# A change to a kernel

A Trainium2 kernel in raw Bass. Each change is traced through the code before it is run; then its result is given, and at the end why.

## The inputs

The reference program's inputs, by name, type and shape:

~~~text
x: float32 [1, 256, 512]
ctx_512: float32 [1, 4096, 128]
L0_xattn_Wq: float32 [2048, 512]
L0_xattn_w_kc_q: float32 [16, 128, 384]
L0_xattn_w_kc_kv: float32 [16, 128, 128]
L0_xattn_W_qr: float32 [16, 384, 64]
L0_xattn_W_kr: float32 [16, 128, 64]
L0_xattn_Wo: float32 [512, 2048]
L0_attn_Wqa: float32 [512, 128]
L0_attn_Wqb: float32 [128, 1536]
L0_attn_Wkva: float32 [512, 192]
L0_attn_Wkvb: float32 [128, 1024]
L0_attn_Wo: float32 [512, 512]
L0_ffn_router_w: float32 [32, 512]
L0_ffn_e_bias: float32 [32]
L0_ffn_W_gate: float32 [32, 512, 256]
L0_ffn_W_up: float32 [32, 512, 256]
L0_ffn_W_down: float32 [32, 256, 512]
L0_ffn_shared_gate: float32 [512, 512]
L0_ffn_shared_up: float32 [512, 512]
L0_ffn_shared_down: float32 [512, 512]
~~~

## The kernel

This version passes the check below. Parts that the changes do not touch are left out, as marked.

~~~python
from contextlib import ExitStack
import numpy as np
import concourse.bass as bass
from concourse import mybir
F32 = mybir.dt.float32
BF16 = mybir.dt.bfloat16
ACT = mybir.ActivationFunctionType
ALU = mybir.AluOpType
AX = mybir.AxisListType
P = 128
T = 256
TT = T // P
D = 512
DC = D // P
L = 4096
LT = L // P
H = 16
NPAIR = H // 2
K = 128
CQ = 384
R = 64
GROUP = 4
SLOTS = 2 * LT // GROUP
HALF = SLOTS // 2
VW = 2 * K + 1
NH2 = 16
PE2, NOPE = 64, 32
QW = PE2 + NOPE
V2 = 32
E = 32
FI = 256
FC = FI // P
CAP = 10
SLOT = 32
GE = P // SLOT
NG = E // GE
W_GU = DC * 2 * FI
W_EXP = W_GU + FC * D
RING = 11
RING_LOW = 8
QK_BUFS, SM_BUFS = 4, 5
SH_EARLY = 2
XPW = E * CAP + SLOT - CAP
ROUTE_GROUPS, TOP_GROUPS, TOP_EXPERTS, ROUTE_SCALE = 8, 3, 4, 2.5
NEG = -3.0e38
EPS = 1e-5
C_ID, C_MASK, C_EARLY, C_ONES, C_IOTA, C_COS, C_SIN = 0, 128, 512, 640, 768, 784, 1040
C_END = 1296
W_PAIR = DC * 2 * K + (CQ // P) * 2 * K + (CQ // P) * 2 * R
# ... lines 50 to 64 left out
PLAN, AUX = aux_plan()
LAST_KEY = max(n for s in PLAN for n, step in s if step[0] == "k")
LAST_MAX = max(n for s in PLAN for n, step in s if step[0] == "m")
# ... lines 68 to 84 left out
ROPE_AFTER, PER_ROPE = 18, 8
BEFORE = before_loop()
PAIR_BUFS = 6
def wait(eng, sem, value):
    if isinstance(value, int) and value <= 0:
        return
    eng.wait_ge(sem, value)
def wait_apart(eng, sem, value, passed):
    if not isinstance(value, int):
        eng.wait_ge(sem, value)
        eng.sem_inc(passed, 1)
    else:
        wait(eng, sem, value)
def layer(nc, a, out, stage=3):
    with ExitStack() as ctx:
        def sb(name, shape, dt=F32):
            return ctx.enter_context(nc.sbuf_tensor(name, shape, dt))
        def ps(name, cols):
            return ctx.enter_context(nc.psum_tensor(name, [P, cols], F32))
        def sem(name):
            return ctx.enter_context(nc.semaphore(name))
        top = [0]
        arena = sb("arena", [P, 53100])
        def cut(cols, at=None):
            o = top[0] if at is None else at
            if at is None:
                top[0] += cols
            return arena[:, o:o + cols]
        vx = cut(LT * VW // 2).bitcast(BF16).rearrange("p (t w) -> p t w", w=VW)
        kt_hi = cut(L // 2).bitcast(BF16)
        kt_lo = cut(L // 2).bitcast(BF16)
        stage_at = top[0]
# ... lines 117 to 125 left out
        q_at = top[0]
# ... lines 127 to 134 left out
        xnT = cut(DC * T).rearrange("p (c s) -> p c s", c=DC)
        const = cut(C_END)
        w_at = top[0]
# ... lines 138 to 148 left out
        negm = cut(2).bitcast(BF16)
        rsum = cut(2)
        ctx_in = arena[:, k1_at:k1_at + L].rearrange("p (t d) -> p t d", t=LT)
        rope = arena[:, k2_at:k2_at + L].rearrange("p (t c i) -> p t c i", t=LT, c=2)
        kr = arena[:, stage_at:stage_at + 2048].rearrange("p (b t d) -> p b t d", b=2, t=8)
        kr2 = arena[:, stage_at + 2048:stage_at + 4096].rearrange("p (b t d) -> p b t d", b=2, t=8)
        w_pair = arena[:, r_at:r_at + PAIR_BUFS * W_PAIR].rearrange("p (b n) -> p b n", b=PAIR_BUFS)
        wkr_in = arena[:, r_at + PAIR_BUFS * W_PAIR:r_at + PAIR_BUFS * W_PAIR + H * R]
        b_dup = arena[:, r_at + 14080:r_at + 14336].rearrange("p (b n) -> p b n", b=2)
        ctxT = arena[:, q_at + 3072:q_at + 3584].rearrange("p (b n) -> p b n", b=2)
        latT = arena[:, q_at + 3584:q_at + 4096].rearrange("p (b n) -> p b n", b=2)
        w_qb = arena[:, q_at:q_at + 2048].rearrange("p (h w) -> p h w", h=NH2)
        w_kvb = arena[:, q_at + 2048:q_at + 3072]
        w_kb = w_kvb[:, 0:512].rearrange("p (h w) -> p h w", h=NH2)
        w_vb = w_kvb[:, 512:1024]
        qa = arena[:, q_at + 3072:q_at + 3328]
        ckv = arena[:, q_at + 3328:q_at + 3584]
        rope_b = arena[:, q_at + 3584:q_at + 4096].rearrange("p (b n) -> p b n", b=2)
        wa_at = top[0]
        w_a = cut(DC * (P + P + 3 * V2))
        w_qa = w_a[:, 0:512].rearrange("p (c n) -> p c n", c=DC)
        w_kva = w_a[:, 512:1024].rearrange("p (c n) -> p c n", c=DC)
        w_kpe = w_a[:, 1024:1408].rearrange("p (c n) -> p c n", c=DC)
        qhk = arena[:, top[0]:top[0] + 2 * T].rearrange("p (b n) -> p b n", b=2)
        raw = arena[:, top[0]:top[0] + TT * VW].rearrange("p (s w) -> p s w", s=TT)
        wo2 = cut(DC * D).rearrange("p (c n) -> p c n", c=DC)
        high_at = r_at + (RING - RING_LOW) * W_EXP
        qk = arena[:, high_at:high_at + QK_BUFS * 2 * T].rearrange("p (h n) -> p h n", h=QK_BUFS)
        sm = arena[:, high_at + QK_BUFS * 2 * T:high_at + QK_BUFS * 2 * T + SM_BUFS * 3 * P].rearrange("p (h n) -> p h n", h=SM_BUFS)
        pT = arena[:, w_at:w_at + 768].rearrange("p (b n) -> p b n", b=2)
        v2 = arena[:, w_at + 768:w_at + 1792].rearrange("p (s n) -> p s n", s=TT)
        negm2 = arena[:, w_at + 1792:w_at + 1824].rearrange("p (h s) -> p h s", h=NH2)
        sums2 = arena[:, w_at + 1824:w_at + 1856].rearrange("p (s h) -> p s h", h=NH2)
        rsum2 = arena[:, w_at + 1856:w_at + 1888].rearrange("p (s h) -> p s h", h=NH2)
        ring = [arena[:, o:o + W_EXP] for o in [W_EXP * e for e in range(RING_LOW)]
                + [r_at + W_EXP * e for e in range(RING - RING_LOW)]]
        w_router = cut(DC * E).rearrange("p (c e) -> p c e", c=DC)
        bias_e = cut(E)
        sg = arena[:, high_at:high_at + 2048].rearrange("p (c n) -> p c n", c=DC)
# ... lines 188 to 198 left out
        ident = const[:, C_ID:C_ID + P]
        psS = [ps(f"psS{i}", 1024) for i in range(2)]
        psO = [ps(f"psO{i}", 512) for i in range(2)]
        psA = [ps(f"psA{i}", 512) for i in range(2)]
        psE = [psS[0][:, 0:512], psS[0][:, 512:1024]]
        psF = [psS[1][:, 0:512], psS[1][:, 512:1024]]
# ... lines 205 to 220 left out
        qmax_copied = sem("qmax_copied")
        ctx_sum, ctx_done = sem("ctx_sum"), sem("ctx_done")
        ct_mm, ct_copied, lat_mm, lat_copied, o1_mm, x1_done = (
            sem(n) for n in ("ct_mm", "ct_copied", "lat_mm", "lat_copied", "o1_mm", "x1_done"))
        stored = sem("stored")
        ld_wa, ld_wo2, ld_qb, ld_kvb, ld_router, ld_bias = (
            sem(n) for n in ("ld_wa", "ld_wo2", "ld_qb", "ld_kvb", "ld_router", "ld_bias"))
        qa_mm, qa_copied, kpe_mm, kpe_done, kpe_spread, qk_copied, v_mm, v_copied = (
            sem(n) for n in ("qa_mm", "qa_copied", "kpe_mm", "kpe_done", "kpe_spread", "qk_copied", "v_mm", "v_copied"))
        q2_mm, q2_done, s2_mm, s2_max, s2_exp, pT_mm, pT_copied, o2_mm, o2_done, o2T_mm, o2T_copied, x2_mm, x2_done = (
            sem(n) for n in ("q2_mm", "q2_done", "s2_mm", "s2_max", "s2_exp", "pT_mm", "pT_copied", "o2_mm", "o2_done",
                             "o2T_mm", "o2T_copied", "x2_mm", "x2_done"))
        ld_shared = [sem(f"ld_shared{i}") for i in range(3)]
        ld_gu = [sem(f"ld_gu{i}") for i in range(RING)]
        ld_down = [sem(f"ld_down{i}") for i in range(RING)]
        cleared, logit_mm, sig_exp, sel_done, pos_mm, oh_done, ow_done, xp_mm, xp_copied, owT_mm, owT_copied = (
            sem(n) for n in ("cleared", "logit_mm", "sig_exp", "sel_done", "pos_mm", "oh_done", "ow_done", "xp_mm",
                             "xp_copied", "owT_mm", "owT_copied"))
        sh_mm, sh_silu, sh_done, gu_mm, gu_silu, hid_done, hT_mm, hT_copied, y_mm, y_copied, comb_mm, x3_done = (
# ... lines 240 to 244 left out
        def _(sp):
# ... lines 246 to 257 left out
            def copy_keys(q):
                for j in range(2):
                    src = slice(R * j, R * j + R)
                    wait_apart(sp, s_free, q * AUX + LAST_KEY + 1, sp_passed)
                    wait_apart(sp, s_scores, (q - 1) * SLOTS + HALF * (j + 1), sp_passed)
                    sp.dma_start(k1[0:R, j, :], k_hi[src, :]).then_inc(k_copied[j], 16)
                    sp.dma_start(k1[R:2 * R, j, :], k_lo[src, :]).then_inc(k_copied[j], 16)
                    sp.dma_start(k2[0:R, j, :], k_hi[src, :]).then_inc(k_copied[j], 16)
                    sp.dma_start(q1[:, j, :], q1_all[:, bass.ds(q * 2 + j, 1), :].rearrange("p a s -> p (a s)")).then_inc(k_copied[j], 16)
                    sp.dma_start(q2[0:R, j, :], q2_all[0:R, bass.ds(q * 2 + j, 1), :].rearrange("p a s -> p (a s)")).then_inc(k_copied[j], 16)
# ... lines 268 to 271 left out
            sp.wait_ge(qlo_done, H)
            sp.dma_start(w_a, a["w_a"]).then_inc(ld_wa, 16)
            sp.dma_start(w_router, a["w_router"]).then_inc(ld_router, 16)
            sp.dma_start(bias_e, a["e_bias"].partition_broadcast(P)).then_inc(ld_bias, 16)
# ... lines 276 to 279 left out
            sp.wait_ge(s_pv, NPAIR * SLOTS)
            sp.dma_start(w_qb, a["w_qb"]).then_inc(ld_qb, 16)
            sp.dma_start(w_kvb, a["w_kvb"]).then_inc(ld_kvb, 16)
            sp.wait_ge(ctx_done, H)
            sp.dma_start(wo2, a["w_o2"]).then_inc(ld_wo2, 16)
            def load_expert(e, part, done):
                sp.dma_start(ring[e % RING][:, part], a["w_exp"][e][:, part]).then_inc(done[e % RING], 16)
            gate_up, down = slice(0, W_GU), slice(W_GU, W_EXP)
            for e in range(RING):
# ... lines 289 to 291 left out
                load_expert(e, down, ld_down)
            sp.wait_ge(pT_mm, NH2)
            for i, w in enumerate((sg, su)):
                sp.dma_start(w, a["w_shared"][i]).then_inc(ld_shared[i], 16)
# ... lines 296 to 309 left out
        def _(pool):
            for n in range(4):
                if n == 0:
                    pool.wait_ge(ld_ctx, 16)
                    pool.wait_ge(ld_rope, 16)
                wait(pool, kr_done, n - 1)
                t = slice(8 * n, 8 * n + 8)
                for half in range(2):
# ... lines 318 to 320 left out
                    nc.gpsimd.tensor_tensor(kr2[:, n % 2, :, o].rearrange("p t (i e) -> p t i e", e=2),
                                            ctx_in[:, t, i].rearrange("p t (i e) -> p t i e", e=2),
                                            sin, ALU.mult).then_inc(rot_done, 1)
            def bring(q):
                wait_apart(pool, s_aux, (q - 1) * AUX + LAST_MAX + 1, pool_passed)
                h = q * 2
                nc.gpsimd.tensor_copy(q_max, q1_all[:, bass.ds(h, 2), :]).then_inc(qmax_copied, 1)
                nc.gpsimd.tensor_copy(wkr_now[:, 0, :], wkr_hi[:, bass.ds(q * P, P)]).then_inc(qmax_copied, 1)
                nc.gpsimd.tensor_copy(wkr_now[:, 1, :], wkr_lo[:, bass.ds(q * P, P)]).then_inc(qmax_copied, 1)
            pool.wait_ge(qhi_done, 2)
            pool.wait_ge(wkr_split, 2)
            bring(0)
            pool.wait_ge(kr_done, 4)
            pool.wait_ge(qmax_copied, 3)
            one2 = float(np.array([0x3F803F80], np.uint32).view(np.float32)[0])
            nc.gpsimd.memset(arena[R:R + 1, k2_at:k2_at + L], one2).then_inc(ones_done, 1)
            pool.wait_ge(ones_done, 1)
            def normalise(h):
                o = ctx_all[:, :, bass.ds(h, 1), :].rearrange("p s a d -> p (s a) d")
                wait_apart(pool, s_rsum, h + 1, pool_passed)
                nc.gpsimd.tensor_tensor(o, raw[:, :, 0:K], raw[:, :, K + 1:VW], ALU.add).then_inc(ctx_sum, 1)
                wait_apart(pool, ctx_sum, h + 1, pool_passed)
                nc.gpsimd.tensor_tensor(o, o, rsum.unsqueeze(2).to_broadcast([P, TT, K]), ALU.mult).then_inc(ctx_done, 1)
            pool.wait_ge(qhi_done, H)
            bring(1)
            normalise(0)
            with pool.Fori(2, NPAIR) as q:
                bring(q)
                normalise(q * 2 - 3)
                normalise(q * 2 - 2)
            for h in range(H - 3, H):
                normalise(h)
            pool.wait_ge(q2_mm, NH2)
            nc.gpsimd.memset(arena[:, q_at:q_at + 2048], 0.0).then_inc(cleared, 1)
            pool.wait_ge(x2_mm, 1)
            nc.gpsimd.memset(xpT[:, :, E * CAP:XPW], 0.0).then_inc(cleared, 1)
        @block.scalar
        def _(act):
            def std(n):
                act.wait_ge(ln_var, n)
                nc.scalar.activation(mv.rearrange("p (s c) -> p s c", c=4)[:, 0:TT, 2], mv.rearrange("p (s c) -> p s c", c=4)[:, 0:TT, 1], ACT.Sqrt).then_inc(ln_std, 1)
                for s in range(TT):
                    act.wait_ge(ln_tr, TT * (n - 1) + s + 1)
                    nc.scalar.copy(xnT[:, :, P * s:P * s + P], psE[s].rearrange("p (c s) -> p c s", c=DC)).then_inc(ln_T, 1)
            std(1)
            def rope_high(n):
                act.wait_ge(kr_done, n + 1)
                nc.scalar.copy(vx[:, 8 * n:8 * n + 8, 0:K], kr[:, n % 2]).then_inc(vhi_done, 1)
                act.wait_ge(krT_done, n + 1)
                nc.scalar.copy(kt_hi[:, 1024 * n:1024 * n + 1024], psS[0][:, :]).then_inc(kthi_done, 1)
                if n == 0:
                    act.wait_ge(ld_wkr, 16)
                    nc.scalar.copy(wkr_hi, wkr_in).then_inc(wkr_split, 1)
            def query(what, h):
                if what == "hk":
                    act.wait_ge(qhk_mm, h + 1)
                    wait(act, q_mm, h - 1)
                    nc.scalar.copy(qhk[:, h % 2, :], psO[h % 2][:, 0:T]).then_inc(qhk_copied, 1)
                elif what == "b":
                    act.wait_ge(b_mm, h + 1)
                    nc.scalar.copy(b_dup[:, h % 2, :].rearrange("p (a r) -> p a r", a=2),
                                   psF[h % 2][:, 0:R].unsqueeze(1).to_broadcast([P, 2, R])).then_inc(b_copied, 1)
                else:
                    act.wait_ge(q_mm, h + 1)
                    nc.scalar.copy(q1_all[:, h, :], psF[h % 2][:, T:2 * T]).then_inc(qhi_done, 1)
            def aux(q, n, step):
                if step[0] == "k":
                    act.wait_ge(s_aux, q * AUX + n + 1)
                    wait(act, k_copied[0], q * 80)
                    wait(act, k_copied[1], q * 80)
                    nc.scalar.copy(k_hi[:, 512 * step[1]:512 * step[1] + 512], psA[n % 2][:, :]).then_inc(s_khi, 1)
                elif step[0] == "t":
                    act.wait_ge(s_aux, q * AUX + n + 1)
                    nc.scalar.copy(q2[R:R + 1, step[1], :], psA[n % 2][R:R + 1, 0:T]).then_inc(s_free, 1)
            def head_out(p, j):
                hd = p * 2 + j
                act.wait_ge(s_pv, hd * HALF + HALF)
                wait(act, ctx_done, hd)
                for st in range(TT):
                    nc.scalar.copy(raw[:, st, :], psO[st][:, 0:VW]).then_inc(s_out, 1)
            def body(p, ahead=True):
                for s in range(SLOTS):
                    t = p * SLOTS + s
# ... lines 404 to 427 left out
            for h in range(H):
                act.wait_ge(ct_mm, h + 1)
                wait(act, lat_mm, h - 1)
                nc.scalar.copy(ctxT[:, h % 2, :], psS[0][:, 512 * (h % 2):512 * (h % 2) + T]).then_inc(ct_copied, 1)
            std(2)
            act.wait_ge(qa_mm, 1)
            nc.scalar.copy(qa, psA[0][:, 0:T]).then_inc(qa_copied, 1)
            act.wait_ge(qa_mm, 2)
            nc.scalar.copy(ckv, psA[1][:, 0:T]).then_inc(qa_copied, 1)
            def nope_part(h):
                act.wait_ge(q2_mm, h + 1)
                wait(act, s2_mm, h - QK_BUFS + 1)
                nc.scalar.copy(qk[PE2:QW, h % QK_BUFS, :], psE[h % 2][PE2:QW, :]).then_inc(qk_copied, 1)
                if h == 0:
                    for st in range(TT):
                        act.wait_ge(v_mm, st + 1)
                        nc.scalar.copy(v2[:, st, :], psA[st][:, :]).then_inc(v_copied, 1)
            def exps(h):
                m = sm[:, h % SM_BUFS, :]
                act.wait_ge(s2_max, h + 1)
                nc.scalar.activation(m[:, 0:P], m[:, 0:P], ACT.Exp, bias=negm2[:, h, 0:1],
                                     accum_out=sums2[:, 0, h:h + 1]).then_inc(s2_exp, 1)
                nc.scalar.activation(m[:, P:3 * P], m[:, P:3 * P], ACT.Exp, bias=negm2[:, h, 1:2],
                                     accum_out=sums2[:, 1, h:h + 1]).then_inc(s2_exp, 1)
            def weights_back(h):
                act.wait_ge(pT_mm, h + 1)
                wait(act, o2_mm, h - 1)
                nc.scalar.copy(pT[:, h % 2, :], psA[h % 2][:, 0:3 * P]).then_inc(pT_copied, 1)
            act.wait_ge(kpe_done, 1)
            nc.scalar.copy(qk[0:PE2, 1:QK_BUFS, T:2 * T], qk[0:PE2, 0:1, T:2 * T].to_broadcast([PE2, QK_BUFS - 1, T])).then_inc(kpe_spread, 1)
            for i in range(NH2 + 3):
                if i < NH2:
                    nope_part(i)
                if i >= 3:
                    weights_back(i - 3)
                if 0 <= i - 1 < NH2:
                    exps(i - 1)
            act.wait_ge(o2T_mm, 1)
            nc.scalar.copy(xnT.rearrange("p c s -> p (c s)"), psS[0][:, :]).then_inc(o2T_copied, 1)
            std(3)
            def group_silu(g):
                act.wait_ge(gu_mm, g + 1)
                wait(act, hT_mm, g - 1)
                nc.scalar.activation(hid[:, g % 2, :], psF[g % 2][:, 0:FI], ACT.Silu).then_inc(gu_silu, 1)
            def group_back(g):
                act.wait_ge(hT_mm, g + 1)
                wait(act, y_mm, g - 1)
                nc.scalar.copy(hT[:, g % 2].rearrange("p c n -> p (c n)"), psE[g % 2][:, 0:FI]).then_inc(hT_copied, 1)
            def weights_by_slot():
                for i in range(NG // 2):
                    act.wait_ge(owT_mm, i + 1)
                    nc.scalar.copy(owT[:, 2 * i:2 * i + 2, :].rearrange("p g t -> p (g t)"), psA[i % 2][:, :]).then_inc(owT_copied, 1)
            act.wait_ge(logit_mm, 1)
            nc.scalar.activation(small[0], psA[0][:, 0:TT * E], ACT.Exp, scale=-1.0).then_inc(sig_exp, 1)
            for i in range(DC):
                if i == SH_EARLY:
                    for c in range(DC):
                        act.wait_ge(xp_mm, c + 1)
                        nc.scalar.copy(xpT[:, c, 0:E * CAP], psE[c % 2][:, 0:E * CAP]).then_inc(xp_copied, 1)
                    group_silu(0)
                    weights_by_slot()
# ... lines 489 to 495 left out
        def _(dve):
            def low_query(h):
                dve.wait_ge(qhi_done, h + 1)
                nc.vector.tensor_tensor(q2_all[0:R, h, :], psF[h % 2][0:R, T:2 * T], q1_all[0:R, h, :], ALU.subtract).then_inc(qlo_done, 1)
            steps = [0]
            def link(ins):
                steps[0] += 1
                ins.then_inc(dve_step, 1)
                dve.wait_ge(dve_step, steps[0])
            def layernorm(n):
                st = bn[:, 0:12].rearrange("p (s c) -> p s c", c=6)
                m = mv.rearrange("p (s c) -> p s c", c=4)
                for s in range(TT):
                    link(nc.vector.bn_stats(st[:, s, :], x[:, s, :]))
                for s in range(TT):
                    link(nc.vector.bn_aggr(m[:, s, 0:2], st[:, s, :]))
                nc.vector.tensor_scalar_add(m[:, 0:TT, 1], m[:, 0:TT, 1], EPS).then_inc(ln_var, 1)
                dve.wait_ge(ln_std, n)
                link(nc.vector.reciprocal(m[:, 0:TT, 3], m[:, 0:TT, 2]))
                for s in range(TT):
                    nc.vector.tensor_scalar(xn[:, s, :], x[:, s, :], m[:, s, 0:1], m[:, s, 3:4],
                                            ALU.subtract, ALU.mult).then_inc(ln_xn, 1)
            dve.wait_ge(ld_const, 16)
            nc.vector.tensor_copy(ident_b, ident).then_inc(ident_done, 1)
            link(nc.vector.memset(vx[:, :, K:K + 1], 1.0))
            dve.wait_ge(ld_x, 16)
            layernorm(1)
            def rope_rows(n):
                t = slice(8 * n, 8 * n + 8)
                if n == 0:
                    dve.wait_ge(ld_ctx, 16)
                    dve.wait_ge(ld_rope, 16)
                wait(dve, vhi_done, n - 1)
                wait(dve, krT_done, n - 1)
                link(nc.vector.tensor_tensor(kr[:, n % 2].rearrange("p t (i e) -> p t i e", e=2),
                                             ctx_in[:, t, :].rearrange("p t (i e) -> p t i e", e=2),
                                             rope[:, t, 0, :].unsqueeze(3).to_broadcast([P, 8, 64, 2]), ALU.mult))
                dve.wait_ge(rot_done, 2 * n + 2)
                nc.vector.tensor_tensor(kr[:, n % 2], kr[:, n % 2], kr2[:, n % 2], ALU.add).then_inc(kr_done, 1)
            def rope_low(n):
                t = slice(8 * n, 8 * n + 8)
                dve.wait_ge(vhi_done, n + 1)
                nc.vector.tensor_tensor(vx[:, t, K + 1:VW], kr[:, n % 2], vx[:, t, 0:K], ALU.subtract).then_inc(vlo_done, 1)
                dve.wait_ge(vlo_done, n + 1)
                dve.wait_ge(kthi_done, n + 1)
                nc.vector.tensor_tensor(kt_lo[:, 1024 * n:1024 * n + 1024], psS[0][:, :],
                                        kt_hi[:, 1024 * n:1024 * n + 1024], ALU.subtract).then_inc(ktlo_done, 1)
                if n == 0:
                    dve.wait_ge(wkr_split, 1)
                    nc.vector.tensor_tensor(wkr_lo, wkr_in, wkr_hi, ALU.subtract).then_inc(wkr_split, 1)
            def aux(q, n, step):
# ... lines 547 to 549 left out
                if step[0] == "k":
                    c = slice(512 * step[1], 512 * step[1] + 512)
                    dve.wait_ge(s_khi, q * 8 + step[1] + 1)
                    nc.vector.tensor_tensor(k_lo[:, c], psA[n % 2][:, :], k_hi[:, c], ALU.subtract).then_inc(s_free, 1)
                elif step[0] == "m":
                    _, c, j, st = step
                    nc.vector.reduce_max(maxes[:, TT * j + st, c:c + 1], psA[n % 2][:, :], AX.X).then_inc(s_free, 1)
                if n == LAST_MAX:
                    dve.wait_ge(s_free, q * AUX + n + 1)
# ... lines 559 to 561 left out
            def one_over_sum(p, j):
                hd = p * 2 + j
                dve.wait_ge(s_out, hd * 2 + 2)
                wait(dve, ctx_done, hd)
                nc.vector.reciprocal(rsum, raw[:, :, K]).then_inc(s_rsum, 1)
            def body(p, ahead=True):
                for s in range(SLOTS):
                    t = p * SLOTS + s
# ... lines 570 to 595 left out
            for h in range(H):
                dve.wait_ge(lat_mm, h + 1)
                wait(dve, o1_mm, h - 1)
                nc.vector.tensor_copy(latT[:, h % 2, :], psA[h % 2][:, 0:T]).then_inc(lat_copied, 1)
            dve.wait_ge(o1_mm, H)
            for st in range(TT):
                ins = nc.vector.tensor_tensor(x[:, st, :], psO[st][:, :], x[:, st, :], ALU.add)
            ins.then_inc(x1_done, 1)
            dve.wait_ge(x1_done, 1)
            layernorm(2)
            cos2, sin2 = const[:, C_COS:C_COS + T], const[:, C_SIN:C_SIN + T]
            def roped(out_ap, bank, b):
                link(nc.vector.tensor_tensor(out_ap, bank[0:PE2, 0:T], cos2[0:PE2, :], ALU.mult))
                link(nc.vector.tensor_tensor(rope_b[0:PE2, b, :], bank[0:PE2, T:2 * T], sin2[0:PE2, :], ALU.mult))
                return nc.vector.tensor_tensor(out_ap, out_ap, rope_b[0:PE2, b, :], ALU.add)
            dve.wait_ge(kpe_mm, 1)
            roped(qk[0:PE2, 0, T:2 * T], psO[0], 0).then_inc(kpe_done, 1)
            dve.wait_ge(kpe_done, 1)
            scale = float(np.float32(1.0) / np.sqrt(np.float32(QW)))
            for h in range(NH2 + 1):
                if h < NH2:
                    dve.wait_ge(q2_mm, h + 1)
                    wait(dve, s2_mm, h - QK_BUFS + 1)
                    roped(qk[0:PE2, h % QK_BUFS, 0:T], psE[h % 2], h % 2).then_inc(q2_done, 1)
                if h:
                    g = h - 1
                    m = sm[:, g % SM_BUFS, :]
                    dve.wait_ge(s2_mm, h)
                    wait(dve, pT_mm, g - SM_BUFS + 1)
                    link(nc.vector.scalar_tensor_tensor(m, psF[g % 2][:, 0:3 * P], scale, const[:, C_MASK:C_MASK + 3 * P], ALU.mult, ALU.add))
                    nc.vector.tensor_reduce(negm2[:, g, 0:1], m[:, 0:P], AX.X, ALU.max, negate=True)
                    nc.vector.tensor_reduce(negm2[:, g, 1:2], m[:, P:3 * P], AX.X, ALU.max, negate=True).then_inc(s2_max, 1)
            dve.wait_ge(s2_exp, 2 * NH2)
            link(nc.vector.reciprocal(rsum2.rearrange("p s h -> p (s h)"), sums2.rearrange("p s h -> p (s h)")))
            dve.wait_ge(o2_mm, NH2)
            for st in range(TT):
                nc.vector.tensor_tensor(xn[:, st, :].rearrange("p (h v) -> p h v", h=NH2), psO[st][:, :].rearrange("p (h v) -> p h v", h=NH2),
                                        rsum2[:, st, :].unsqueeze(2).to_broadcast([P, NH2, V2]), ALU.mult).then_inc(o2_done, 1)
            dve.wait_ge(x2_mm, 1)
            for st in range(TT):
# ... lines 636 to 639 left out
            def te(i):
                return small[i].rearrange("p (t e) -> p t e", t=TT)
            def first(out_ap, v, width, count, tmp):
                top8, gt, eq, cum, left = tmp
                n = slice(0, width)
# ... lines 645 to 695 left out
            for t in range(TT):
                dve.wait_ge(oh_done, t + 1)
                nc.vector.tensor_tensor(ow[:, t, :, 0:CAP], oh[:, t, :].rearrange("p (e s) -> p e s", e=E),
                                        te(5)[:, t, :].unsqueeze(2).to_broadcast([P, E, CAP]), ALU.mult).then_inc(ow_done, 1)
            def shared_product(i):
                dve.wait_ge(sh_silu, i + 1)
                nc.vector.tensor_tensor(hs[:, i, :], sh_bank[i][:, T:2 * T], hs[:, i, :], ALU.mult).then_inc(sh_done, 1)
            for i in range(SH_EARLY):
                shared_product(i)
            for g in range(NG):
                dve.wait_ge(gu_silu, g + 1)
                nc.vector.tensor_tensor(hid[:, g % 2, :], psF[g % 2][:, FI:2 * FI], hid[:, g % 2, :], ALU.mult).then_inc(hid_done, 1)
                dve.wait_ge(y_mm, g + 1)
                wait(dve, comb_mm, g - 1)
                nc.vector.tensor_copy(y[:, g % 2, :], psA[g % 2][:, :]).then_inc(y_copied, 1)
                if g == 0:
                    for i in range(SH_EARLY, DC):
# ... lines 713 to 718 left out
        def _(pe):
            mm = nc.tensor.matmul
            def xn_transposes(n):
                for s in range(TT):
                    pe.wait_ge(ln_xn, TT * (n - 1) + s + 1)
                    for c in range(DC):
                        last = nc.tensor.transpose(psE[s][:, P * c:P * c + P], xn[:, s, P * c:P * c + P], ident)
                    last.then_inc(ln_tr, 1)
# ... lines 727 to 729 left out
            def rope_transposes(n):
                pe.wait_ge(kr_done, n + 1)
                wait(pe, ktlo_done, n)
                for i in range(8):
                    last = nc.tensor.transpose(psS[0][:, P * i:P * i + P], kr[:, n % 2, i, :], ident)
                last.then_inc(krT_done, 1)
            def query(what, h, c=0):
# ... lines 737 to 754 left out
                else:
                    pe.wait_ge(b_copied, h + 1)
                    pe.wait_ge(qhk_copied, h + 1)
                    mm(psF[h % 2][:, T:2 * T], b_dup[:, h % 2, :], qhk[:, h % 2, :], start=True, stop=True).then_inc(q_mm, 1)
            def aux(q, n, step):
                bank = psA[n % 2]
                wait(pe, s_free, q * AUX + n - 1)
                if step[0] == "k":
# ... lines 763 to 766 left out
                    mm(bank[:, :], wkr_now[:, 0, :], kt_lo[:, c], start=False, stop=False)
                    mm(bank[:, :], wkr_now[:, 1, :], kt_hi[:, c], start=False, stop=True).then_inc(s_aux, 1)
                elif step[0] == "m":
                    _, c, j, st = step
                    if j == 0 and st == 0:
                        pe.wait_ge(s_khi, q * 8 + c + 1)
                    r = slice(R * j, R * j + R)
                    mm(bank[:, :], q_max[r, j, P * st:P * st + P], k_hi[r, 512 * c:512 * c + 512], start=True, stop=True).then_inc(s_aux, 1)
                else:
                    j = step[1]
# ... lines 777 to 780 left out
            def aux_part(q, s, part):
                for n, step in PLAN[s][part]:
                    aux(q, n, step)
# ... lines 784 to 797 left out
            def context_hi(p, s):
                g, t = s % HALF, p * SLOTS + s
                pe.wait_ge(s_phi, t + 1)
                for st in range(TT):
                    if g == 0:
                        wait(pe, s_out, p * 4 + 2 * (s // HALF) - 1 + st)
                    for i in range(GROUP):
                        mm(psO[st][:, 0:VW], p_hi[:, s % 2, T * i + P * st:T * i + P * st + P], vx[:, GROUP * g + i, :],
                           start=g == 0 and i == 0, stop=False)
            def context_lo(p, s):
                g, t = s % HALF, p * SLOTS + s
                pe.wait_ge(s_plo, t + 1)
                for i in range(GROUP):
                    for st in range(TT):
                        last = mm(psO[st][:, 0:K + 1], p_lo[:, s % 2, T * i + P * st:T * i + P * st + P], vx[:, GROUP * g + i, 0:K + 1],
                                  start=False, stop=g == HALF - 1 and i == GROUP - 1)
                last.then_inc(s_pv, 1)
            def body(p, ahead=True):
                for s in range(SLOTS):
                    if s < SLOTS - 1 or ahead:
# ... lines 818 to 850 left out
            for h in range(H + 2):
# ... lines 852 to 856 left out
                if 1 <= h <= H:
                    g = h - 1
                    pe.wait_ge(ct_copied, g + 1)
                    wait(pe, lat_copied, g - 1)
                    mm(psA[g % 2][:, 0:T], wkv[:, g, :], ctxT[:, g % 2, :], start=True, stop=True).then_inc(lat_mm, 1)
                if h >= 2:
                    g = h - 2
# ... lines 864 to 867 left out
            xn_transposes(2)
            pe.wait_ge(ln_T, 2 * TT)
            pe.wait_ge(ld_wa, 16)
            pe.wait_ge(lat_copied, H)
            for n, w in enumerate((w_qa, w_kva)):
                for c in range(DC):
                    last = mm(psA[n][:, 0:T], w[:, c, :], xnT[:, c, :], start=c == 0, stop=c == DC - 1)
                last.then_inc(qa_mm, 1)
            pe.wait_ge(x1_done, 1)
            for n, o in ((0, NOPE), (1, 0)):
                for c in range(DC):
                    last = mm(psO[0][0:PE2, T * n:T * n + T], w_kpe[:, c, o:o + PE2], xnT[:, c, :], start=c == 0, stop=c == DC - 1)
            last.then_inc(kpe_mm, 1)
            pe.wait_ge(qa_copied, 2)
            pe.wait_ge(ld_kvb, 16)
            def values():
                for st in range(TT):
                    mm(psA[st][:, :], ckv[:, P * st:P * st + P], w_vb, start=True, stop=True).then_inc(v_mm, 1)
            def queries(h):
                if h == 0:
                    pe.wait_ge(ld_qb, 16)
                wait(pe, q2_done, h - 1)
                wait(pe, qk_copied, h - 1)
                bank = psE[h % 2]
                mm(bank[0:QW, 0:T], w_qb[:, h, NOPE:P], qa, start=True, stop=True)
                mm(bank[0:PE2, T:2 * T], w_qb[:, h, 0:PE2], qa, start=True, stop=True)
                mm(bank[PE2:QW, T:2 * T], w_kb[:, h, :], ckv, start=True, stop=True).then_inc(q2_mm, 1)
            def scores2(h):
                if h == 0:
                    pe.wait_ge(kpe_spread, 1)
                pe.wait_ge(q2_done, h + 1)
                pe.wait_ge(qk_copied, h + 1)
                wait(pe, s2_max, h - 1)
                q, k = qk[0:QW, h % QK_BUFS, 0:T], qk[0:QW, h % QK_BUFS, T:2 * T]
                mm(psF[h % 2][:, 0:P], q[:, 0:P], k[:, 0:P], start=True, stop=True)
                mm(psF[h % 2][:, P:3 * P], q[:, P:T], k, start=True, stop=True).then_inc(s2_mm, 1)
            def transposes2(h):
                if h == 0:
                    pe.wait_ge(v_copied, TT)
                pe.wait_ge(s2_exp, 2 * h + 2)
                wait(pe, pT_copied, h - 1)
                for i in range(3):
                    last = nc.tensor.transpose(psA[h % 2][:, P * i:P * i + P], sm[:, h % SM_BUFS, P * i:P * i + P], ident)
                last.then_inc(pT_mm, 1)
            def values2(h):
                pe.wait_ge(pT_copied, h + 1)
                w = slice(V2 * h, V2 * h + V2)
                mm(psO[0][:, w], pT[:, h % 2, 0:P], v2[:, 0, w], start=True, stop=True)
                mm(psO[1][:, w], pT[:, h % 2, P:2 * P], v2[:, 0, w], start=True, stop=False)
                mm(psO[1][:, w], pT[:, h % 2, 2 * P:3 * P], v2[:, 1, w], start=False, stop=True).then_inc(o2_mm, 1)
            for h in range(NH2 + 5):
                if h < NH2:
                    queries(h)
# ... lines 921 to 946 left out
            def shared_hidden(i):
                for n, w in enumerate((sg, su)):
                    if i == 0:
                        pe.wait_ge(ld_shared[n], 16)
                    for c in range(DC):
                        last = mm(sh_bank[i][:, T * n:T * n + T], w[:, c, P * i:P * i + P], xnT[:, c, :], start=c == 0, stop=c == DC - 1)
                last.then_inc(sh_mm, 1)
            def shared_out(i):
                if i == 0:
                    pe.wait_ge(ld_shared[2], 16)
                pe.wait_ge(sh_done, i + 1)
                for st in range(TT):
                    mm(psO[st][:, :], hs[:, i, P * st:P * st + P], sd[:, i, :], start=False, stop=False)
# ... lines 960 to 965 left out
            mm(psA[1][:, E:2 * E], ones, chosen[:, 0, :], start=True, stop=False)
            mm(psA[1][:, E:2 * E], early, chosen[:, 1, :], start=False, stop=True).then_inc(pos_mm, 1)
            pe.wait_ge(oh_done, TT)
            pe.wait_ge(cleared, 2)
# ... lines 970 to 974 left out
            def weights_by_slot():
                pe.wait_ge(ow_done, TT)
                for i in range(NG // 2):
                    wait(pe, owT_copied, i - 1)
                    for n in range(2):
                        for st in range(TT):
                            o = T * n + P * st
                            last = nc.tensor.transpose(psA[i % 2][:, o:o + P], ow[:, st, GE * (2 * i + n):GE * (2 * i + n + 1), :].rearrange("p e s -> p (e s)"), ident)
                    last.then_inc(owT_mm, 1)
            pe.wait_ge(xp_copied, DC)
            def gate_up(g):
                pe.wait_ge(sh_done, min(g, 1) + 1)
                wait(pe, hid_done, g - 1)
                for j in range(GE):
                    e = GE * g + j
                    pe.wait_ge(ld_gu[e % RING], 16 * (e // RING + 1))
                for c in range(DC):
                    for j in range(GE):
                        e = GE * g + j
                        last = mm(psF[g % 2][SLOT * j:SLOT * j + SLOT, :], xpT[:, c, CAP * e:CAP * e + SLOT], ring[e % RING][:, 2 * FI * c:2 * FI * (c + 1)],
                                  start=c == 0, stop=c == DC - 1)
                last.then_inc(gu_mm, 1)
# ... lines 997 to 1016 left out
            def combine(g):
                if g == 0:
                    pe.wait_ge(sh_done, DC)
                pe.wait_ge(y_copied, g + 1)
                for st in range(TT):
                    last = mm(psO[st][:, :], owT[:, g, P * st:P * st + P], y[:, g % 2, :], start=g == 0, stop=g == NG - 1)
                last.then_inc(comb_mm, 1)
# ... lines 1024 to 1036 left out
def constants():
# ... lines 1038 to 1040 left out
    causal = np.where(i[:, None] >= i[None, :], 0, NEG)
    c[:, C_MASK:C_MASK + P] = causal
    c[:, C_MASK + 2 * P:C_MASK + 3 * P] = causal
    c[:, C_EARLY:C_EARLY + P] = i[:, None] < i[None, :]
    c[:, C_ONES:C_ONES + P] = 1
    c[:, C_IOTA:C_IOTA + 16] = np.arange(16)
    inv = (np.float32(10000.0) ** (-np.arange(0, 64, 2, dtype=np.float32) / np.float32(64))).astype(np.float32)
    ang = (np.arange(T, dtype=np.float32)[:, None] * inv[None, :]).astype(np.float32)
    c[0:32, C_COS:C_COS + T] = c[32:64, C_COS:C_COS + T] = np.cos(ang).T
    c[64:96, C_COS:C_COS + T] = 1
    c[0:32, C_SIN:C_SIN + T] = -np.sin(ang).T
    c[32:64, C_SIN:C_SIN + T] = np.sin(ang).T
    inv = (np.float32(1.0) / np.float32(10000.0) ** (np.arange(0, K, 2, dtype=np.float32) / np.float32(K))).astype(np.float32)
    ang = (np.arange(L, dtype=np.float32)[:, None] * inv[None, :]).astype(np.float32)
    sin = np.sin(ang)
    sin[:, 0:32] *= -1
    rope = np.stack([np.cos(ang), sin], 1).reshape(LT, P, 2, 64).transpose(1, 0, 2, 3)
    return c, np.ascontiguousarray(rope, np.float32)
def rows(w, parts=P):
    return np.asarray(w).reshape(-1, parts, w.shape[1]).transpose(1, 0, 2)
def lay_out(i):
    g = {k: np.asarray(v) for k, v in i.items()}
    const, rope = constants()
    arrays = {"x": g["x"], "const": const, "rope": rope}
# ... lines 1065 to 1068 left out
    arrays["w_pair"] = np.stack([np.concatenate([
        wq[:, :, 2 * K * n:2 * K * n + 2 * K].reshape(P, -1),
        wk[:, :, 2 * n:2 * n + 2].reshape(P, -1), wr[:, :, 2 * n:2 * n + 2].reshape(P, -1)], 1) for n in range(NPAIR)])
    arrays["w_kr"] = g["L0_xattn_W_kr"].transpose(1, 0, 2).reshape(P, H * R)
    arrays["w_kv"] = g["L0_xattn_w_kc_kv"].transpose(2, 0, 1)
    arrays["w_o1"] = rows(g["L0_xattn_Wo"].T)
    kva = g["L0_attn_Wkva"]
    kpe = kva[:, P:]
    even, odd = kpe[:, 0::2], kpe[:, 1::2]
    arrays["w_a"] = np.concatenate([rows(g["L0_attn_Wqa"]).reshape(P, -1), rows(kva[:, :P]).reshape(P, -1),
                                    rows(np.concatenate([odd, even, odd], 1)).reshape(P, -1)], 1)
    qb = g["L0_attn_Wqb"].reshape(P, NH2, QW)
    pe = qb[:, :, NOPE:]
    arrays["w_qb"] = np.concatenate([pe[:, :, 1::2], pe[:, :, 0::2], pe[:, :, 1::2], qb[:, :, :NOPE]], 2)
    kvb = g["L0_attn_Wkvb"].reshape(P, NH2, NOPE + V2)
    arrays["w_kvb"] = np.concatenate([kvb[:, :, :NOPE].reshape(P, -1), kvb[:, :, NOPE:].reshape(P, -1)], 1)
    arrays["w_o2"] = rows(g["L0_attn_Wo"])
    arrays["w_router"] = rows(g["L0_ffn_router_w"].T)
    arrays["e_bias"] = g["L0_ffn_e_bias"]
    arrays["w_shared"] = np.stack([rows(g[f"L0_ffn_shared_{n}"].T) for n in ("gate", "up", "down")])
    up = [g[f"L0_ffn_W_{n}"].reshape(E, DC, P, FI) for n in ("gate", "up")]
    down = g["L0_ffn_W_down"].reshape(E, FC, P, D).transpose(0, 2, 1, 3).reshape(E, P, -1)
    arrays["w_exp"] = np.concatenate([np.concatenate(up, 3).transpose(0, 2, 1, 3).reshape(E, P, -1), down], 2)
    return {k: np.ascontiguousarray(v) for k, v in arrays.items()}
def kernel(**inputs):
    import concourse.bacc as bacc
    from concourse.bass_utils import run_bass_kernel_spmd
    nc = bacc.Bacc("TRN2", target_bir_lowering=False, num_devices=1)
    arrays = lay_out(inputs)
    aps = {n: nc.dram_tensor(n, v.shape, F32, kind="ExternalInput").ap() for n, v in arrays.items()}
    out = nc.dram_tensor("out", (1, T, D), F32, kind="ExternalOutput").ap()
    layer(nc, aps, out)
    r = run_bass_kernel_spmd(nc, [arrays], core_ids=[0])
    return r.results[0]["out"]
~~~

## The check

Each version is built for the chip and then run in the instruction-level simulator with its race detector on. The run must end, and the outputs must be finite and agree with the reference within bounds. A version can fail by a data race, a semaphore race, a deadlock, NaN or inf, wrong values, a read of memory that it has not written, or a refusal by the build. The simulator fills memory that was never written with NaN and refuses most reads of bytes that still belong to an earlier tile.

## Change 1, to the kernel above

~~~diff
--- before.py
+++ after.py
@@ -104,7 +104,7 @@
         def sem(name):
             return ctx.enter_context(nc.semaphore(name))
         top = [0]
-        arena = sb("arena", [P, 53100])
+        arena = sb("arena", [P, 53200])
         def cut(cols, at=None):
             o = top[0] if at is None else at
             if at is None:
@@ -155,26 +155,25 @@
         w_pair = arena[:, r_at:r_at + PAIR_BUFS * W_PAIR].rearrange("p (b n) -> p b n", b=PAIR_BUFS)
         wkr_in = arena[:, r_at + PAIR_BUFS * W_PAIR:r_at + PAIR_BUFS * W_PAIR + H * R]
         b_dup = arena[:, r_at + 14080:r_at + 14336].rearrange("p (b n) -> p b n", b=2)
-        ctxT = arena[:, q_at + 3072:q_at + 3584].rearrange("p (b n) -> p b n", b=2)
-        latT = arena[:, q_at + 3584:q_at + 4096].rearrange("p (b n) -> p b n", b=2)
+        ctxT = arena[:, w_at:w_at + 512].rearrange("p (b n) -> p b n", b=2)
+        latT = arena[:, w_at + 512:w_at + 1024].rearrange("p (b n) -> p b n", b=2)
         w_qb = arena[:, q_at:q_at + 2048].rearrange("p (h w) -> p h w", h=NH2)
-        w_kvb = arena[:, q_at + 2048:q_at + 3072]
-        w_kb = w_kvb[:, 0:512].rearrange("p (h w) -> p h w", h=NH2)
-        w_vb = w_kvb[:, 512:1024]
-        qa = arena[:, q_at + 3072:q_at + 3328]
-        ckv = arena[:, q_at + 3328:q_at + 3584]
-        rope_b = arena[:, q_at + 3584:q_at + 4096].rearrange("p (b n) -> p b n", b=2)
+        w_kvb = arena[:, q_at + 2048:q_at + 3584]
+        w_qn, w_kn, w_vb = w_kvb[:, 0:512], w_kvb[:, 512:1024], w_kvb[:, 1024:1536]
+        qa = arena[:, q_at + 3584:q_at + 3840]
+        ckv = arena[:, q_at + 3840:q_at + 4096]
         wa_at = top[0]
-        w_a = cut(DC * (P + P + 3 * V2))
+        w_a = cut(DC * 3 * P)
         w_qa = w_a[:, 0:512].rearrange("p (c n) -> p c n", c=DC)
         w_kva = w_a[:, 512:1024].rearrange("p (c n) -> p c n", c=DC)
-        w_kpe = w_a[:, 1024:1408].rearrange("p (c n) -> p c n", c=DC)
+        w_kpe = w_a[:, 1024:1536].rearrange("p (c n) -> p c n", c=DC)
         qhk = arena[:, top[0]:top[0] + 2 * T].rearrange("p (b n) -> p b n", b=2)
         raw = arena[:, top[0]:top[0] + TT * VW].rearrange("p (s w) -> p s w", s=TT)
         wo2 = cut(DC * D).rearrange("p (c n) -> p c n", c=DC)
         high_at = r_at + (RING - RING_LOW) * W_EXP
         qk = arena[:, high_at:high_at + QK_BUFS * 2 * T].rearrange("p (h n) -> p h n", h=QK_BUFS)
         sm = arena[:, high_at + QK_BUFS * 2 * T:high_at + QK_BUFS * 2 * T + SM_BUFS * 3 * P].rearrange("p (h n) -> p h n", h=SM_BUFS)
+        rope_b = arena[:, high_at + 4096:high_at + 4096 + 2 * T].rearrange("p (b n) -> p b n", b=2)
         pT = arena[:, w_at:w_at + 768].rearrange("p (b n) -> p b n", b=2)
         v2 = arena[:, w_at + 768:w_at + 1792].rearrange("p (s n) -> p s n", s=TT)
         negm2 = arena[:, w_at + 1792:w_at + 1824].rearrange("p (h s) -> p h s", h=NH2)
@@ -227,6 +226,7 @@
             sem(n) for n in ("ld_wa", "ld_wo2", "ld_qb", "ld_kvb", "ld_router", "ld_bias"))
         qa_mm, qa_copied, kpe_mm, kpe_done, kpe_spread, qk_copied, v_mm, v_copied = (
             sem(n) for n in ("qa_mm", "qa_copied", "kpe_mm", "kpe_done", "kpe_spread", "qk_copied", "v_mm", "v_copied"))
+        nope_mm, q2_turned, kpe_turned = sem("nope_mm"), sem("q2_turned"), sem("kpe_turned")
         q2_mm, q2_done, s2_mm, s2_max, s2_exp, pT_mm, pT_copied, o2_mm, o2_done, o2T_mm, o2T_copied, x2_mm, x2_done = (
             sem(n) for n in ("q2_mm", "q2_done", "s2_mm", "s2_max", "s2_exp", "pT_mm", "pT_copied", "o2_mm", "o2_done",
                              "o2T_mm", "o2T_copied", "x2_mm", "x2_done"))
@@ -350,6 +350,10 @@
                 normalise(q * 2 - 2)
             for h in range(H - 3, H):
                 normalise(h)
+            for h in range(NH2):
+                pool.wait_ge(q2_turned, 2 * h + 2)
+                q = qk[0:PE2, h % QK_BUFS, 0:T]
+                nc.gpsimd.tensor_tensor(q, q, rope_b[0:PE2, h % 2, :], ALU.add).then_inc(q2_done, 1)
             pool.wait_ge(q2_mm, NH2)
             nc.gpsimd.memset(arena[:, q_at:q_at + 2048], 0.0).then_inc(cleared, 1)
             pool.wait_ge(x2_mm, 1)
@@ -435,13 +439,13 @@
             act.wait_ge(qa_mm, 2)
             nc.scalar.copy(ckv, psA[1][:, 0:T]).then_inc(qa_copied, 1)
             def nope_part(h):
-                act.wait_ge(q2_mm, h + 1)
+                act.wait_ge(nope_mm, h // 4 + 1)
                 wait(act, s2_mm, h - QK_BUFS + 1)
-                nc.scalar.copy(qk[PE2:QW, h % QK_BUFS, :], psE[h % 2][PE2:QW, :]).then_inc(qk_copied, 1)
+                nc.scalar.copy(qk[PE2:QW, h % QK_BUFS, :], psA[1][NOPE * (h % 4):NOPE * (h % 4 + 1), :]).then_inc(qk_copied, 1)
                 if h == 0:
                     for st in range(TT):
                         act.wait_ge(v_mm, st + 1)
-                        nc.scalar.copy(v2[:, st, :], psA[st][:, :]).then_inc(v_copied, 1)
+                        nc.scalar.copy(v2[:, st, :], psF[st][:, :]).then_inc(v_copied, 1)
             def exps(h):
                 m = sm[:, h % SM_BUFS, :]
                 act.wait_ge(s2_max, h + 1)
@@ -452,7 +456,7 @@
             def weights_back(h):
                 act.wait_ge(pT_mm, h + 1)
                 wait(act, o2_mm, h - 1)
-                nc.scalar.copy(pT[:, h % 2, :], psA[h % 2][:, 0:3 * P]).then_inc(pT_copied, 1)
+                nc.scalar.copy(pT[:, h % 2, :], psA[0][:, 0:3 * P]).then_inc(pT_copied, 1)
             act.wait_ge(kpe_done, 1)
             nc.scalar.copy(qk[0:PE2, 1:QK_BUFS, T:2 * T], qk[0:PE2, 0:1, T:2 * T].to_broadcast([PE2, QK_BUFS - 1, T])).then_inc(kpe_spread, 1)
             for i in range(NH2 + 3):
@@ -604,19 +608,22 @@
             dve.wait_ge(x1_done, 1)
             layernorm(2)
             cos2, sin2 = const[:, C_COS:C_COS + T], const[:, C_SIN:C_SIN + T]
-            def roped(out_ap, bank, b):
-                link(nc.vector.tensor_tensor(out_ap, bank[0:PE2, 0:T], cos2[0:PE2, :], ALU.mult))
-                link(nc.vector.tensor_tensor(rope_b[0:PE2, b, :], bank[0:PE2, T:2 * T], sin2[0:PE2, :], ALU.mult))
-                return nc.vector.tensor_tensor(out_ap, out_ap, rope_b[0:PE2, b, :], ALU.add)
+            def turn(out_ap, bank, b, done):
+                nc.vector.tensor_tensor(out_ap, bank[0:PE2, 0:T], cos2[0:PE2, :], ALU.mult).then_inc(done, 1)
+                nc.vector.tensor_tensor(rope_b[0:PE2, b, :], bank[PE2:P, 0:T], sin2[PE2:P, :], ALU.mult).then_inc(done, 1)
             dve.wait_ge(kpe_mm, 1)
-            roped(qk[0:PE2, 0, T:2 * T], psO[0], 0).then_inc(kpe_done, 1)
+            kpe = qk[0:PE2, 0, T:2 * T]
+            turn(kpe, psO[0], 0, kpe_turned)
+            dve.wait_ge(kpe_turned, 2)
+            nc.vector.tensor_tensor(kpe, kpe, rope_b[0:PE2, 0, :], ALU.add).then_inc(kpe_done, 1)
             dve.wait_ge(kpe_done, 1)
             scale = float(np.float32(1.0) / np.sqrt(np.float32(QW)))
             for h in range(NH2 + 1):
                 if h < NH2:
                     dve.wait_ge(q2_mm, h + 1)
                     wait(dve, s2_mm, h - QK_BUFS + 1)
-                    roped(qk[0:PE2, h % QK_BUFS, 0:T], psE[h % 2], h % 2).then_inc(q2_done, 1)
+                    wait(dve, q2_done, h - 1)
+                    turn(qk[0:PE2, h % QK_BUFS, 0:T], psE[h % 2], h % 2, q2_turned)
                 if h:
                     g = h - 1
                     m = sm[:, g % SM_BUFS, :]
@@ -874,27 +881,28 @@
                     last = mm(psA[n][:, 0:T], w[:, c, :], xnT[:, c, :], start=c == 0, stop=c == DC - 1)
                 last.then_inc(qa_mm, 1)
             pe.wait_ge(x1_done, 1)
-            for n, o in ((0, NOPE), (1, 0)):
-                for c in range(DC):
-                    last = mm(psO[0][0:PE2, T * n:T * n + T], w_kpe[:, c, o:o + PE2], xnT[:, c, :], start=c == 0, stop=c == DC - 1)
+            for c in range(DC):
+                last = mm(psO[0][:, 0:T], w_kpe[:, c, :], xnT[:, c, :], start=c == 0, stop=c == DC - 1)
             last.then_inc(kpe_mm, 1)
             pe.wait_ge(qa_copied, 2)
             pe.wait_ge(ld_kvb, 16)
             def values():
                 for st in range(TT):
-                    mm(psA[st][:, :], ckv[:, P * st:P * st + P], w_vb, start=True, stop=True).then_inc(v_mm, 1)
+                    mm(psF[st][:, :], ckv[:, P * st:P * st + P], w_vb, start=True, stop=True).then_inc(v_mm, 1)
             def queries(h):
                 if h == 0:
                     pe.wait_ge(ld_qb, 16)
-                wait(pe, q2_done, h - 1)
-                wait(pe, qk_copied, h - 1)
-                bank = psE[h % 2]
-                mm(bank[0:QW, 0:T], w_qb[:, h, NOPE:P], qa, start=True, stop=True)
-                mm(bank[0:PE2, T:2 * T], w_qb[:, h, 0:PE2], qa, start=True, stop=True)
-                mm(bank[PE2:QW, T:2 * T], w_kb[:, h, :], ckv, start=True, stop=True).then_inc(q2_mm, 1)
+                if h % 4 == 0:
+                    wait(pe, qk_copied, h)
+                    w = slice(NOPE * h, NOPE * (h + 4))
+                    mm(psA[1][:, 0:T], w_qn[:, w], qa, start=True, stop=True)
+                    mm(psA[1][:, T:2 * T], w_kn[:, w], ckv, start=True, stop=True).then_inc(nope_mm, 1)
+                wait(pe, q2_turned, 2 * h - 2)
+                mm(psE[h % 2][:, 0:T], w_qb[:, h, :], qa, start=True, stop=True).then_inc(q2_mm, 1)
             def scores2(h):
                 if h == 0:
                     pe.wait_ge(kpe_spread, 1)
+                    pe.wait_ge(v_copied, TT)
                 pe.wait_ge(q2_done, h + 1)
                 pe.wait_ge(qk_copied, h + 1)
                 wait(pe, s2_max, h - 1)
@@ -902,12 +910,10 @@
                 mm(psF[h % 2][:, 0:P], q[:, 0:P], k[:, 0:P], start=True, stop=True)
                 mm(psF[h % 2][:, P:3 * P], q[:, P:T], k, start=True, stop=True).then_inc(s2_mm, 1)
             def transposes2(h):
-                if h == 0:
-                    pe.wait_ge(v_copied, TT)
                 pe.wait_ge(s2_exp, 2 * h + 2)
-                wait(pe, pT_copied, h - 1)
+                wait(pe, pT_copied, h)
                 for i in range(3):
-                    last = nc.tensor.transpose(psA[h % 2][:, P * i:P * i + P], sm[:, h % SM_BUFS, P * i:P * i + P], ident)
+                    last = nc.tensor.transpose(psA[0][:, P * i:P * i + P], sm[:, h % SM_BUFS, P * i:P * i + P], ident)
                 last.then_inc(pT_mm, 1)
             def values2(h):
                 pe.wait_ge(pT_copied, h + 1)
@@ -1047,9 +1053,8 @@
     inv = (np.float32(10000.0) ** (-np.arange(0, 64, 2, dtype=np.float32) / np.float32(64))).astype(np.float32)
     ang = (np.arange(T, dtype=np.float32)[:, None] * inv[None, :]).astype(np.float32)
     c[0:32, C_COS:C_COS + T] = c[32:64, C_COS:C_COS + T] = np.cos(ang).T
-    c[64:96, C_COS:C_COS + T] = 1
-    c[0:32, C_SIN:C_SIN + T] = -np.sin(ang).T
-    c[32:64, C_SIN:C_SIN + T] = np.sin(ang).T
+    c[64:96, C_SIN:C_SIN + T] = -np.sin(ang).T
+    c[96:128, C_SIN:C_SIN + T] = np.sin(ang).T
     inv = (np.float32(1.0) / np.float32(10000.0) ** (np.arange(0, K, 2, dtype=np.float32) / np.float32(K))).astype(np.float32)
     ang = (np.arange(L, dtype=np.float32)[:, None] * inv[None, :]).astype(np.float32)
     sin = np.sin(ang)
@@ -1076,12 +1081,12 @@
     kpe = kva[:, P:]
     even, odd = kpe[:, 0::2], kpe[:, 1::2]
     arrays["w_a"] = np.concatenate([rows(g["L0_attn_Wqa"]).reshape(P, -1), rows(kva[:, :P]).reshape(P, -1),
-                                    rows(np.concatenate([odd, even, odd], 1)).reshape(P, -1)], 1)
+                                    rows(np.concatenate([even, odd, odd, even], 1)).reshape(P, -1)], 1)
     qb = g["L0_attn_Wqb"].reshape(P, NH2, QW)
     pe = qb[:, :, NOPE:]
-    arrays["w_qb"] = np.concatenate([pe[:, :, 1::2], pe[:, :, 0::2], pe[:, :, 1::2], qb[:, :, :NOPE]], 2)
+    arrays["w_qb"] = np.concatenate([pe[:, :, i::2] for i in (0, 1, 1, 0)], 2)
     kvb = g["L0_attn_Wkvb"].reshape(P, NH2, NOPE + V2)
-    arrays["w_kvb"] = np.concatenate([kvb[:, :, :NOPE].reshape(P, -1), kvb[:, :, NOPE:].reshape(P, -1)], 1)
+    arrays["w_kvb"] = np.concatenate([qb[:, :, :NOPE].reshape(P, -1), kvb[:, :, :NOPE].reshape(P, -1), kvb[:, :, NOPE:].reshape(P, -1)], 1)
     arrays["w_o2"] = rows(g["L0_attn_Wo"])
     arrays["w_router"] = rows(g["L0_ffn_router_w"].T)
     arrays["e_bias"] = g["L0_ffn_e_bias"]
~~~

### Trace

1. Hunks in order.
 - `arena` grows from 53100 to 53200 columns.
 - `ctxT`, `latT` move from `q_at+3072` to `w_at`. `w_kvb` becomes 1536 wide, split into `w_qn`, `w_kn`, `w_vb`. `qa`, `ckv` move to `q_at+3584`.
 - `w_a` becomes 1536 wide. `rope_b` moves to `high_at + 4096`.
 - New semaphores `nope_mm`, `q2_turned`, `kpe_turned`.
 - Pool gains 16 adds that increment `q2_done`.
 - `nope_part` reads `psA[1]`, v2 copies read `psF`, `weights_back` reads `psA[0]`.
 - DVE `roped` becomes `turn`, which reads partitions 64:128 of the bank.
 - PE: one 128-row kpe product, `values` into `psF`, batched nope products, one query product per head, transposes only in `psA[0]`, and the `v_copied` wait moved to `scores2`.
 - Host: cos/sin rows and weight orders.

2. Space. 53200 × 4 = 212800 bytes; the Trainium skill gives about 208 KiB usable per partition, so hardly any bytes remain. The cuts grow by 1536 − 1408 = 128 columns against 100 added, so the old arena needed 28 spare columns. Lines 117–148 are left out and the sum cannot be formed. Nothing printed shows an overflow.

3. Layout by number. `w_kvb` covers q_at+2048..3584, `qa` 3584..3840, `ckv` 3840..4096: disjoint. W_EXP = 2048 + 1024 = 3072, so `high_at` = r_at + 9216. `qk` takes 2048 columns and `sm` 1920, ending at 3968; `rope_b` starts at 4096 and ends at 4608, or r_at+13824. The upper ring ends at `high_at`. `wkr_in` occupied r_at+13056..14080, but was last read for `wkr_split`, long before. `b_dup` starts at 14080.

4. Can the load of `sd` meet `rope_b`? Its line is among 296–309, left out. If it stands there, `sp.wait_ge(pT_mm, NH2)` precedes it on SP. That count follows scores of head 15, which waited `q2_done` 16, hence Pool's last read. No conflict follows from the printed lines.

5. `ctxT`/`latT` at w_at..w_at+1024. What lines 138–148 put there is left out. The write comes after `ct_mm`, when the pair loop is over. Later overlays: `pT` 0..768 and `v2` 768..1792. ACT writes `v2` after `v_mm`; PE reaches `values` only past `pe.wait_ge(x1_done, 1)`, and x1 follows `dve.wait_ge(o1_mm, H)`. The last reads of `latT` are therefore done, and `ctxT`'s reads are earlier still.

6. Does the wider `w_kvb` load clobber live bytes? SP waits `s_pv` at NPAIR × SLOTS first. The old `ctxT` that used 3072..3584 has moved away, so DMA and ACT no longer share it. `qa` and `ckv` are written after `qa_mm`, whose products follow `pe.wait_ge(lat_copied, H)`.

7. Rotary arithmetic. Weight order is even, odd, odd, even. Bank rows 0:64 are even, odd; rows 64:128 are odd, even. Output rows 0:32 = even·cos + odd·(−sin), with `c[64:96, C_SIN...] = -np.sin`; rows 32:64 = odd·cos + even·sin, with rows 96:128 = sin. The old code computed the same from its odd, even pair. The removed cosine ones in rows 64:96 have no printed reader: `cos2` is read at `[0:PE2]` only.

8. Nope columns. `w_qn` holds 16 × 32 = 512 columns, head-major. For h = 4, `w` = 128:256, giving heads 4..7 on partitions 0,32,64,96. `NOPE * (h % 4)` picks head 4 at 0 and head 7 at 96:128. q is in columns 0:256 and k in 256:512, matching `qk`'s halves. The two products share bank `psA[1]`, and the second `start` clears the bits, but each is a single complete matmul, so no sum is lost.

9. Operand legality. `turn`'s second op reads one PSUM tensor at partition 64 and `sin2` at 64, writing at 0: only one SBUF tensor input and one PSUM input. Pool's add reads and writes SBUF only, both inputs at partition 0. ACT moves quadrants 0..96 to 64. All starts are multiples of 32, and writes to PSUM remain PE's.

10. DVE and Pool handshake. For h = 0, `turn` raises `q2_turned` to 2; Pool waits 2h+2 = 2, adds, and `q2_done` becomes 1. For h = 2, DVE waits `q2_done` ≥ 1, so `rope_b[0]` of head 0 has been read. For h = 15 it waits 14; Pool waits 32. The kpe use of `rope_b[0]` closes with `dve.wait_ge(kpe_done, 1)`, and its add waits `kpe_turned` 2. Slot reuse in `qk`: DVE waits `s2_mm` ≥ h−3, and Pool comes after DVE. PE reuses `psE[h % 2]` after `q2_turned` ≥ 2h−2, which is both ops of head h−2. Each new semaphore has one incrementing engine.

11. `psA[1]` and `psA[0]`. `queries(0)` follows `qa_copied` 2, so `ckv` has left `psA[1]`. `queries(4)` waits `qk_copied` 4, so heads 0..3 are out. Transposes of head h wait `pT_copied` ≥ h, so the single bank `psA[0]` has been emptied of head h−1. The removed alternate bank leaves no older reader.

12. `psF` for the values. ACT copies both halves and raises `v_copied` to 2; `scores2(0)` waits TT = 2 before writing `psF[0]`, and `scores2(1)` comes after on PE. The place of the call to `values()` is within lines 921–946, left out; it must precede `scores2(0)`. The old `transposes2(0)` wait required only that it precede that, so this is a residual risk of a hang.

13. Does the batch wait deadlock? `queries(4)` needs ACT `nope_part(3)`, at i = 3. Before it ACT runs `exps(1)` at i = 2, which needs `scores2(1)`. That fits if the scores trail queries by at most two trips. In the middle, `queries(8)` needs `nope_part(7)`; before it `weights_back(3)` at i = 6 needs `transposes2(3)`, which must be issued by PE trip 7, a lag of at most 4. `weights_back(3)` also needs `o2_mm` ≥ 2, head 1, at lag 5 by trip 6. The last batch, `queries(12)`, has the same distances. The loop's printed bound `NH2 + 5` allows a last stage at lag 5, so transposes at lag 3 or 4 fit. The lags themselves are left out.

14. The tighter transpose wait. `transposes2(h)` needs `weights_back(h-1)` at i = h+2, behind `nope_part(h+2)`, whose batch PE issues no later than trip h+2. With transposes at lag 2 or more, queries come first in the trip. No cycle shows.

15. Pool afterwards. `pool.wait_ge(q2_mm, NH2)` still guards the memset of q_at..2048, where only `w_qb` lies; `w_qn` and the rest start at 2048. Pool now reaches it after its adds, which do not wait on `cleared`.

16. Weighing. Arithmetic, banks and counts agree. The riskiest new access is PE's `values` and `scores2` sharing `psF`, closed by `pe.wait_ge(v_copied, TT)` given a suitable unseen call place; next is the reuse of `w_at`, whose earlier owner is unseen. No printed line yields a fault, so the forecast is a pass.

Verdict before the run: it passes the check (chance of passing: 80 in 100).

### Result

The version passed the check.

## Why change 1 passed

A near version failed with a data race:

~~~text
RaceCondition: Single-core race (core 0)
WRITE(arena) without proper synchronization with prior op WRITE(arena) that updates ld_kvb to 16, but this WRITE only waited on ld_kvb >= 0. The prior op is SDMA packets on HWDGE queue of SP (qSPDynamicHW) engines 0,1,2,3,4,5,6,7,8,9,10,11,12,13,14,15 (#99 on engine 0).
Prior Instruction I-159 :  SP DMACopy out=[dt.float32@arena_set+26640:[[53200, 128], [1, 1536]]] in=[dt.float32@w_kvb_set:[[1536, 128], [1, 1536]]] queue=qSPDynamicHW mode=Copy oob_is_err=True cce_op=AluOpType.bypass single_packet=False ant_dge_precooked=True  update:S[ld_kvb]+=16
[cut]
~~~

From that version to this one:

~~~diff
--- before.py
+++ after.py
@@ -156,6 +156,6 @@
         wkr_in = arena[:, r_at + PAIR_BUFS * W_PAIR:r_at + PAIR_BUFS * W_PAIR + H * R]
         b_dup = arena[:, r_at + 14080:r_at + 14336].rearrange("p (b n) -> p b n", b=2)
-        ctxT = arena[:, q_at + 3072:q_at + 3584].rearrange("p (b n) -> p b n", b=2)
-        latT = arena[:, q_at + 3584:q_at + 4096].rearrange("p (b n) -> p b n", b=2)
+        ctxT = arena[:, w_at:w_at + 512].rearrange("p (b n) -> p b n", b=2)
+        latT = arena[:, w_at + 512:w_at + 1024].rearrange("p (b n) -> p b n", b=2)
         w_qb = arena[:, q_at:q_at + 2048].rearrange("p (h w) -> p h w", h=NH2)
         w_kvb = arena[:, q_at + 2048:q_at + 3584]
~~~

The easiest place to break is the wider `w_kvb`. It now covers `q_at+2048` to `q_at+3584`, where the kernel before the change stopped at `q_at+3072`, exactly where its `ctxT` began. SP issues the load after `sp.wait_ge(s_pv, NPAIR * SLOTS)`. ACT writes `ctxT` in its loop over `H` heads, waiting only on `ct_mm` and `lat_mm`. Nothing printed orders that loop with the load: the wait on `ld_kvb` is PE's, after the qa and kpe products.

The near version kept `ctxT` at `q_at+3072`, so 512 columns were shared. Its message shows the `w_kvb` DMA writing 1536 columns and a later arena write that had waited on `ld_kvb >= 0`. That second instruction is cut; it is likely ACT's copy into `ctxT`. The old `latT`, at `q_at+3584`, did not touch `w_kvb`.

The line that keeps this version right is `ctxT = arena[:, w_at:w_at + 512]`. The deciding rule, from the message, is that an engine's write to bytes that an earlier DMA writes needs proper synchronization with that DMA, such as a wait on its semaphore; the Trainium skill says the same of a DMA, whose data has landed only at the full count. Here the bytes are separate, so no wait is needed. The chip was not run.

The trace in hindsight. The forecast was right. Step 6 decided it: "The old `ctxT` that used 3072..3584 has moved away, so DMA and ACT no longer share it", which is the near version's fault. Step 16 ranked the shared `psF` and the reuse of `w_at` higher and passed over this overlap. Steps 2, 4, 5, 12 and 13 rested on left-out lines; the pass settles for the simulator that the space sum fits, that `w_at` was free, that `values()` is called in time and that the stage lags do not deadlock.

To carry over. When a DMA destination is widened inside a hand-cut arena, list every buffer under the added columns and check that each one's writers and readers are ordered with the load, or have been moved off it.
